# A change to a kernel

A Trainium2 kernel in raw Bass. Each change is traced through the code before it is run; then its result is given, and at the end why.

## The inputs

From the reference program:

~~~python
kernel_name = 'mk_adaln_d1_jaxref_r8_e04ca5'
~~~

The reference program's inputs, by name, type and shape:

~~~text
L0_attn_x: float32 [8, 256, 256]
L0_attn_qkv_w: float32 [768, 256]
L0_attn_proj_w: float32 [256, 256]
L0_attn_proj_b: float32 [256]
L0_ffn_gate_w: float32 [16, 256]
L0_ffn_w1: bfloat16 [16, 176, 256]
L0_ffn_w2: bfloat16 [16, 256, 176]
L0_ffn_w3: bfloat16 [16, 176, 256]
L0_ffn_sw1: bfloat16 [352, 256]
L0_ffn_sw2: bfloat16 [256, 352]
L0_ffn_sw3: bfloat16 [352, 256]
L0_c: float32 [8, 256]
L0_wmod: float32 [256, 1536]
~~~

## The kernel

This version passes the check below. Parts that the changes do not touch are left out, as marked.

~~~python
from contextlib import ExitStack
import concourse.bass as bass
import numpy as np
from concourse import mybir
F32 = mybir.dt.float32
I32 = mybir.dt.int32
BF16 = mybir.dt.bfloat16
ALU = mybir.AluOpType
ACT = mybir.ActivationFunctionType
AX = mybir.AxisListType
B, N, D = 8, 256, 256
T = B * N
P = 128
C = D // P
TT = T // P
U = N // P
HEADS, HD, WIN = 32, 8, 8
QB = 16
KB = 2 * QB
GH = 8
OC = GH * HD
G = D // OC
BL = P // QB
# ... lines 24 to 26 left out
E, I, SI, TOPK = 16, 176, 352, 2
IH = I // 2
SK = -(-SI // P)
PARTS = 3
PB = 32 * PARTS
NS = (T * TOPK + E * (P - 1)) // P
RING = 4
GT = 4
# ... lines 35 to 44 stand in the diff
for _n, _k in (("ident", P), ("window", QB), ("octets", KB), ("nhalf", 2), ("rev", E), ("lane", P), ("tile", NS),
               ("turn", TOPK * TT), ("row1", 1), ("one", E)):
# ... lines 47 to 49 left out
BCW = P + U * BL * QB + 2 * P
def build(nc, x, wqkvT, projT, proj_b, cT, wmod, gateT, w13T, w2T, sw13T, sw2T, cf, cb, out):
    ctx = ExitStack()
    with ctx:
        def sb(name, shape, dt=F32):
            return ctx.enter_context(nc.sbuf_tensor(name, shape, dt))
        def sem(name):
            return ctx.enter_context(nc.semaphore(name))
# ... lines 58 to 73 left out
        staged = first_region[:, :].bitcast(BF16)
# ... lines 75 to 77 left out
        last = Region(second_region)
# ... lines 79 to 81 left out
        early.at = C * T - 11 * D
        xs = sb("xs", [P, TT, D])
# ... lines 84 to 96 left out
        modb = sb("modb", [P, 2, 3 * D])
# ... lines 98 to 109 left out
        at = C * GH * N
# ... lines 111 to 114 left out
        S = region[:, at:at + 2048].rearrange("p (u h q) -> p u h q", u=U, h=GH)
        PT = region[:, at + 2048:at + 4096].rearrange("p (u h q) -> p u h q", u=U, h=GH)
        vbd = region[:, at + 4096:at + 8192].rearrange("p (b o f) -> p b o f", o=G, f=OC)
        vbd_h = region[:, at + 4096:at + 8192].rearrange("p (b m h) -> p b m h", m=KB, h=GH)
# ... lines 119 to 125 left out
        h2 = sb("h2", [P, U, D])
        hx = sb("hx", [P, TT, D])
        gws = sb("gws", [P, C, E])
        zeros = sb("zeros", [P, D])
# ... lines 130 to 136 stand in the diff
        rtop = sb("rtop", [P, TOPK, TT])
        gatew = sb("gatew", [P, TOPK, TT])
        den = sb("den", [P, TT])
        have = sb("have", [P, E])
        tiles_of = sb("tiles_of", [P, ROUNDS + 1, E])
        behind = sb("behind", [P, ROUNDS + 1, E])
        apart = sb("apart", [P, 5, E])
        cnti = sb("cnti", [P, E], I32)
        pos = sb("pos", [P, TOPK * TT])
        posi = sb("posi", [P, 3, TOPK * TT], I32)
# ... lines 147 to 150 left out
        lane_oh = [xT[:, k, 0:T // 2].bitcast(BF16).rearrange("p (t l) -> p t l", l=P) for k in range(TOPK)]
        tile_oh = late.take("k s", (TOPK * TT, NS,), BF16)
# ... lines 153 to 160 stand in the diff
        rT = last.take("j c t", (2, C, P,))
        act_s = last.take("j w", (2, I,))
# ... lines 163 to 172 left out
        before = cbt[:, BCW - 2 * P:BCW - P]
        onesb = cbt[:, BCW - P:BCW]
        addmask = cbt[:, P:P + U * BL * QB].rearrange("p (u b t) -> p u b t", u=U, t=QB)
# ... lines 176 to 182 stand in the diff
        MB = [M[u][:, 0:C * P].rearrange("p (c t) -> p c t", c=C) for u in range(U)]
# ... lines 184 to 189 left out
        def UP(s):
            k = s % UPS
            return bank[k // 2][:, (k % 2) * 512:(k % 2) * 512 + 2 * I]
        RTP = bank[1][:, 512:512 + C * P]
        def HT(s):
# ... lines 195 to 202 stand in the diff
        hslots_t = hslots.rearrange("(s p) d -> p s d", p=P)
        yrows = nc.dram_tensor("yrows", [TOPK * T, D], F32, kind="Internal").ap()
        l2_st, l2_mv, l2_ve, l2_rs, l2_xn, l2_mu, l2_h = (sem("l2_" + n) for n in (
            "st", "mv", "ve", "rs", "xn", "mu", "h"))
# ... lines 207 to 214 stand in the diff
        ld_pb = sem("ld_pb")
        rT_p, rT_s, yo_s = (sem(n) for n in ("rT_p", "rT_s", "yo_s"))
        fetch = [sem(f"fetch{k}") for k in range(RING)]
        put = [sem(f"put{k}") for k in range(RING)]
        ld_y = [sem(f"ld_y{k}") for k in range(B)]
        f_a, f_b, f_c, f_d = (sem("f_" + n) for n in "abcd")
        ld_c, ld_w = (sem("ld_" + n) for n in ("c", "w"))
        ld_x = [sem(f"ld_x{k}") for k in range(B)]
        ld_wm = [sem(f"ld_wm{k}") for k in range(3)]
        mod_c = sem("mod_c")
        c_exp, c_den, c_inv, c_silu = (sem("c_" + n) for n in ("exp", "den", "inv", "silu"))
        mod_p, mod_r, g_sgn, g_abs, g_fin, modT_p, modT_s, mod_st, mod_ld, ld_gb = (sem(n) for n in (
            "mod_p", "mod_r", "g_sgn", "g_abs", "g_fin", "modT_p", "modT_s", "mod_st", "mod_ld", "ld_gb"))
        pads, v_z, q_e, v_w, v_e, pb_s = (sem(n) for n in ("pads", "v_z", "q_e", "v_w", "v_e", "pb_s"))
        ln_st, ln_mv, ln_ve, ln_rs, ln_xn = (sem("ln_" + n) for n in ("st", "mv", "ve", "rs", "xn"))
# ... lines 230 to 237 stand in the diff
            if not (isinstance(v, int) and v <= 0):
                eng.wait_ge(s, v)
# ... lines 240 to 249 stand in the diff
            sp.dma_start(cts[:, :, :], cT.rearrange("(c p) b -> p c b", p=P)).then_inc(ld_c, 16)
            wmod_t = wmod.rearrange("(c p) n -> p c n", p=P)
            def load_wmod(k):
                sp.dma_start(wms[:, :, k * 512:(k + 1) * 512], wmod_t[:, :, k * 512:(k + 1) * 512]).then_inc(ld_wm[k], 16)
            def load_x(b):
                sp.dma_start(xs[:, U * b:U * b + U, :], x_t[:, U * b:U * b + U, :]).then_inc(ld_x[b], 16)
# ... lines 256 to 260 left out
            sp.wait_ge(pads, 4)
            for k in range(2):
                for r in (0, WIN + N):
                    sp.dma_start(vd[k, r:r + WIN], vbd[0:WIN, 0].rearrange("p o f -> p (o f)")).then_inc(v_z, 16)
            def spread_q(b):
                wait(sp, q_s, b + 1)
                wait(sp, s_p, U * b)
                for h in range(GH):
                    sp.dma_start(qbd[h:P:GH, :, h, :], qT[h:P:GH, :, :]).then_inc(q_e, 16)
# ... lines 270 to 285 left out
            sp.wait_ge(v_z, 16 * 4)
            values_out(0)
            sp.wait_ge(g_fin, 1)
            sp.dma_start(moddram, modrow[:, :]).then_inc(mod_st, 16)
            values_in(0)
            load_x(2)
            sp.wait_ge(mod_st, 16)
# ... lines 293 to 302 left out
            sp.dma_start(gbb[:, :, :], bass.AP(moddram.tensor, moddram.offset + 5 * D,
                                               [[0, P], [6 * D, B], [1, D]])).then_inc(ld_gb, 16)
            def load_rows(s):
# ... lines 306 to 312 stand in the diff
                load_rows(s)
            y_t = yrows.rearrange("(k b u p) d -> b p k u d", k=TOPK, u=U, p=P)
            sp.wait_ge(y_p, NS)
            for k in range(RING):
                sp.wait_ge(put[k], 16 * len(range(k, NS, RING)))
            for b in range(B):
                for k in range(TOPK):
                    sp.dma_start(yk[:, k, U * b:U * b + U, :], y_t[b, :, k]).then_inc(ld_y[b], 16)
            out_t = out.rearrange("(b u p) d -> b p u d", u=U, p=P)
            for b in range(B):
                sp.wait_ge(f_d, b + 1)
                sp.dma_start(out_t[b], xs[:, U * b:U * b + U, :]).then_inc(st_out, 16)
            sp.wait_ge(st_out, 16 * B)
        @block.gpsimd
        def _(gp):
            gp.memset(pb[:, :], 0.0).then_inc(pads, 1)
            gp.memset(kT[:, :, :], 0.0).then_inc(pads, 1)
            gp.wait_ge(c_silu, 1)
# ... lines 331 to 336 stand in the diff
            gp.memset(tiles_of[:, 0], 0.0)
            gp.memset(behind[:, 0], 0.0)
            gp.memset(apart[:, 4], 0.0).then_inc(pads, 1)
            def load_shared():
                gp.dma_start(sw13[:, :, :], sw13T).then_inc(ld_sw, 16)
                gp.dma_start(sw2[:, :, :], sw2T).then_inc(ld_sw, 16)
            def load_second(k):
                for e in range(0, E, E // 2):
                    gp.dma_start(w2[:, k, e:e + E // 2, :], w2T[:, k, e:e + E // 2, :]).then_inc(ld_w2, 16)
            gp.wait_ge(ld_w, 64)
            def rstd1(b):
                wait(gp, ln_ve, b + 1)
                gp.tensor_tensor(rstd[:, :], ve[:, :], nhalf, ALU.pow).then_inc(ln_rs, 1)
            def rstd2(b):
                wait(gp, l2_ve, b + 1)
                gp.tensor_tensor(rstd2s[:, :], ve2[:, :], nhalf, ALU.pow).then_inc(l2_rs, 1)
            def modulated(b):
                wait(gp, l2_xn, b + 1)
                wait(gp, mod_ld, 16 * (b + 1))
                gp.tensor_tensor(h2[:, :, :], h2[:, :, :],
                                 modb[:, b % 2, 2 * D:3 * D].unsqueeze(1).to_broadcast([P, U, D]), ALU.mult).then_inc(l2_mu, 1)
# ... lines 358 to 396 stand in the diff
                wait(gp, yo_s, s + 1)
                gp.indirect_dma_start(yrows, bass.IndirectOffsetOnAxis(ap=sloti[:, s:s + 1], axis=0),
                                      yo[:, s % RING, :], None, bounds_check=TOPK * T - 1,
                                      oob_is_err=False).then_inc(put[s % RING], 16)
            for s in range(NS):
                give(s)
            for b in range(B):
                gp.wait_ge(f_b, b + 1)
                v = yk[:, 0, U * b:U * b + U, :]
                gp.tensor_tensor(v, v, gbb[:, b, :].unsqueeze(1).to_broadcast([P, U, D]),
                                 ALU.mult).then_inc(f_c, 1)
        @block.scalar
        def _(act):
# ... lines 410 to 441 left out
            def turned_h(b):
                wait(act, xT_p, b + 1)
                if b == 0:
                    act.wait_ge(mod_st, 16)
                for u in range(U):
                    t = U * b + u
                    last = act.activation(xT[:, :, t * P:(t + 1) * P], MB[u], ACT.Copy)
                last.then_inc(xT_s, 1)
            def gate_exp(b):
                wait(act, lg_p, b + 1)
                act.activation(score[:, U * b:U * b + U, :], LG, ACT.Exp, scale=-1.0).then_inc(lg_s, 1)
            def exponent(it, u):
                n = U * it + u
                wait(act, pt_p, n + 1)
                wait(act, z_p, n - U + 1)
                act.activation(PT[:, u].rearrange("p h q -> p (h q)"), SP[u][:, :], ACT.Exp).then_inc(pt_s, 1)
            def main(it, first, after):
# ... lines 459 to 465 left out
                if after:
                    keep_v(it + 1)
# ... lines 468 to 476 stand in the diff
                    act.wait_ge(mod_p, 3)
                    act.dma_start(staged[:, :], w13T[:, 0:STAGE]).then_inc(ld_ew, 16)
# ... lines 479 to 483 left out
            def silu_g(n):
                p = SI - (SK - 1) * P if n % SK == SK - 1 else P
                wait(act, su_p, n + 1)
                wait(act, su_m, n - 1)
                act.activation(act_g[0:p, n % 2, :], SA(n)[0:p], ACT.Silu).then_inc(su_s, 1)
            w13f = region[:, 0:C * E * SI]
            def widen(at, n, k, of):
                m = n // of
# ... lines 492 to 510 stand in the diff
            def silu(s):
                wait(act, up_p, s + 1)
                wait(act, hid_s, s - 1)
# ... lines 514 to 518 left out
            def result(s):
                wait(act, y_p, s + 1)
                wait(act, put[s % RING], 16 * (s // RING))
                act.activation(yo[:, s % RING, :], YP(s), ACT.Copy).then_inc(yo_s, 1)
            silu(0)
            silu(1)
            for s in range(NS):
                turned_hidden(s)
                if s + 2 < NS:
                    silu(s + 2)
# ... lines 529 to 540 stand in the diff
                for u in range(U):
# ... lines 542 to 548 left out
                dve.tensor_scalar(ve[:, :], mv[:, :, 1], EPS, None, ALU.add).then_inc(ln_ve, 1)
# ... lines 550 to 591 left out
            def by_window(it, u):
                n = U * it + u
                wait(dve, s_p, n + 1)
                wait(dve, pt_p, n - U + 1)
                dve.tensor_tensor(S[:, u].rearrange("p h (b t) -> p h b t", t=QB),
                                  SP[u][:, :].rearrange("p (b h t) -> p h b t", b=BL, h=GH),
                                  window.unsqueeze(1).unsqueeze(1).to_broadcast([P, GH, BL, QB]), ALU.mult).then_inc(s_m, 1)
            def less_maximum(it, u):
# ... lines 600 to 602 left out
                dve.tensor_reduce(mx[:, u], sv, AX.X, ALU.max).then_inc(s_mx, 1)
                wait(dve, s_mx, n + 1)
                dve.tensor_tensor(S[:, u].rearrange("p h (o j) -> p (h o) j", j=KB), sv,
# ... lines 606 to 615 stand in the diff
                n = U * it + u
                wait(dve, pr_p, n + 1)
                wait(dve, mod_ld, 16 * (it + 1))
                dve.tensor_tensor(ao[:, u], SP[u][:, 512:512 + D], modb[:, it % 2, 0:D], ALU.mult).then_inc(ga_s, 1)
                wait(dve, ga_s, n + 1)
                dve.tensor_tensor(xs[:, n, :], xs[:, n, :], ao[:, u], ALU.add).then_inc(x1_s, 1)
            def ln2_stats(it):
                wait(dve, x1_s, U * it + U)
# ... lines 624 to 631 left out
                dve.tensor_scalar(ve2[:, :], mv2[:, :, 1], EPS, None, ALU.add).then_inc(l2_ve, 1)
            def ln2_apply(it):
                wait(dve, l2_rs, it + 1)
                wait(dve, l2_h, it)
# ... lines 636 to 638 left out
                last.then_inc(l2_xn, 1)
            links = [0]
            def link(ins):
# ... lines 642 to 679 stand in the diff
                link(dve.tensor_tensor(new, tiles_of[:, r + 1], tiles_of[:, r], ALU.subtract))
# ... lines 681 to 727 stand in the diff
                dve.wait_ge(pb_s, 2 * k - 1)
# ... lines 729 to 736 left out
                last.then_inc(pb_s, 1)
# ... lines 738 to 751 stand in the diff
                link(dve.tensor_scalar(posi[:, 1], posi[:, 0], P - 1, None, ALU.bitwise_and))
# ... lines 753 to 759 stand in the diff
                link(dve.tensor_tensor(tile_oh[:, :, :], tileno.unsqueeze(1).to_broadcast([P, TK, NS]),
                                       posf[:, 1].unsqueeze(2).to_broadcast([P, TK, NS]), ALU.is_equal))
                dve.tensor_tensor(val[:, :, 0], tile_oh[:, :, :], turn.unsqueeze(2).to_broadcast([P, TK, NS]), ALU.mult)
# ... lines 763 to 768 stand in the diff
                link(dve.tensor_scalar(slot[:, 3], slot[:, 1], 0.0, float(NONE), ALU.is_equal, ALU.mult))
                dve.scalar_tensor_tensor(sloti[:, :], slot[:, 2], -1.0, slot[:, 3], ALU.add, ALU.add).then_inc(who_s, 1)
            def times_b(n):
                p = SI - (SK - 1) * P if n % SK == SK - 1 else P
                g, f = divmod(n, SK)
                wait(dve, su_s, n + 1)
                wait(dve, sy_p, GT * (g - 1))
                dve.tensor_tensor(hid_g[0:p, g % 2, f, :], act_g[0:p, n % 2, :], SB(n)[0:p], ALU.mult).then_inc(su_m, 1)
            def base(t):
                wait(dve, sy_p, t + 1)
                dve.tensor_tensor(yg[:, t % 2, :], YP(t), gbb[:, t // U, :], ALU.mult).then_inc(sy_s, 1)
                wait(dve, sy_s, t + 1)
                dve.tensor_tensor(xs[:, t, :], xs[:, t, :], yg[:, t % 2, :], ALU.add).then_inc(sh_s, 1)
            def bases(g):
                for t in range(GT * g, GT * g + GT):
                    base(t)
# ... lines 785 to 819 stand in the diff
                dve.tensor_copy(rT[:, s % 2].rearrange("p c t -> p (c t)"), RTP).then_inc(rT_s, 1)
            def hidden(s):
                wait(dve, silu_s, s + 1)
                wait(dve, ht_p, s - 1)
                dve.tensor_tensor(hid[:, s % 2, :], act_s[:, s % 2, :], UP(s)[:, I:2 * I], ALU.mult).then_inc(hid_s, 1)
            def finish(b):
                dve.wait_ge(f_c, b + 1)
                v = xs[:, U * b:U * b + U, :]
                dve.tensor_tensor(v, v, yk[:, 0, U * b:U * b + U, :], ALU.add).then_inc(f_d, 1)
            rows_turned(0)
            rows_turned(1)
            hidden(0)
            rows_turned(2)
            for s in range(NS):
                if s + 1 < NS:
# ... lines 835 to 850 stand in the diff
            def modulate(j):
                pe.wait_ge(ld_wm[j], 16)
                o = bank[j // 2][0:B, (j % 2) * 512:(j % 2 + 1) * 512]
# ... lines 854 to 862 left out
            def turn_x(b):
                wait(pe, ln_xn, b + 1)
                wait(pe, k_s, b)
                wait(pe, xT_s, b - 2)
                wait(pe, lg_s, b - 2)
# ... lines 868 to 917 left out
            def turn_p(it, u):
# ... lines 919 to 921 left out
                last.then_inc(pt_p, 1)
            def times_v(it, u):
                n = U * it + u
# ... lines 925 to 943 stand in the diff
                wait(pe, o_s, n + 1)
# ... lines 945 to 950 left out
                last.then_inc(pr_p, 1)
            def turn_h(b):
                wait(pe, l2_h, b + 1)
                wait(pe, k_s, min(b + 3, B))
# ... lines 955 to 960 stand in the diff
                last.then_inc(xT_p, 1)
            def gate(b):
# ... lines 963 to 968 left out
                        last = pe.matmul(LG[:, u], xT[:, c, t * P:(t + 1) * P], gws[:, c, :], start=c == 0, stop=c == C - 1)
# ... lines 970 to 986 stand in the diff
                turn_p(it, 0)
# ... lines 988 to 995 stand in the diff
                    make_v(it + 1)
# ... lines 997 to 1017 left out
            def up_shared(n):
                g, f = divmod(n, SK)
                p = SI - (SK - 1) * P if f == SK - 1 else P
                wait(pe, su_m, n - 1)
                for half, o in enumerate((SA(n), SB(n))):
                    for c in range(C):
                        last = pe.matmul(o[0:p], sw13[:, c, half * SI + f * P:half * SI + f * P + p],
                                         xT[:, c, g * GT * P:(g + 1) * GT * P], start=c == 0, stop=c == C - 1)
                last.then_inc(su_p, 1)
            def down_shared(g):
                wait(pe, su_m, SK * (g + 1))
                for i in range(GT):
                    wait(pe, sy_s, GT * g + i - 1)
                    for f in range(SK):
                        p = SI - (SK - 1) * P if f == SK - 1 else P
                        last = pe.matmul(YP(i), hid_g[0:p, g % 2, f, i * P:(i + 1) * P], sw2[0:p, f, :],
                                         start=f == 0, stop=f == SK - 1)
                    last.then_inc(sy_p, 1)
            def sitters():
                pe.wait_ge(val_s, 1)
                for k in range(TOPK * TT):
                    last = pe.matmul(sitting, lane_oh[k // TT][:, k % TT, :], val[:, k].rearrange("p v s -> p (v s)"),
                                     start=k == 0, stop=k == TOPK * TT - 1)
                last.then_inc(slot_p, 1)
            pe.wait_ge(ld_sw, 32)
# ... lines 1043 to 1067 stand in the diff
                for c in range(C):
                    last = pe.transpose(RTP[:, c * P:(c + 1) * P], rows[:, s % RING, c * P:(c + 1) * P], ident)
                last.then_inc(rT_p, 1)
            held = [pe.alloc_register(f"expert_of_tile{k}") for k in range(RING)]
# ... lines 1072 to 1079 stand in the diff
                wait(pe, rT_s, s + 1)
                wait(pe, hid_s, s - UPS + 1)
# ... lines 1082 to 1085 left out
            def turn_hidden(s):
                wait(pe, hid_s, s + 1)
# ... lines 1088 to 1091 left out
            def down(s):
                wait(pe, ht_s, s + 1)
                wait(pe, yo_s, s - 1)
                for k in range(2):
# ... lines 1096 to 1103 stand in the diff
            load_experts(0)
            turn_rows(1)
# ... lines 1106 to 1108 left out
            for s in range(NS):
                turn_hidden(s)
                if s + 2 < NS:
                    if (s + 2) % RING == 0:
                        load_experts((s + 2) // RING)
                    up(s + 2)
# ... lines 1115 to 1122 stand in the diff
    import ml_dtypes
    import concourse.bacc as bacc
# ... lines 1125 to 1148 left out
    cb[:, P:P + U * BL * QB] = np.tile(np.where(ok, 0.0, -1e30).reshape(KB, -1), (G, 1))
# ... lines 1150 to 1183 left out
~~~

## The check

Each version is built for the chip and then run in the instruction-level simulator with its race detector on. The run must end, and the outputs must be finite and agree with the reference within bounds. A version can fail by a data race, a semaphore race, a deadlock, NaN or inf, wrong values, a read of memory that it has not written, or a refusal by the build. The simulator fills memory that was never written with NaN and refuses most reads of bytes that still belong to an earlier tile.

## Change 1, to the kernel above

~~~diff
--- before.py
+++ after.py
@@ -35,10 +35,11 @@
 GROUPS = TT // GT
 STAGE = 2 * C * 6 * D
 REST = C * E * SI - STAGE
-RB = 2
-RT = RB * U
-ROUNDS = B // RB
-ZEROED = 3
+ROUND = (0, TT - 3 * U, TT)
+ROUNDS = len(ROUND) - 1
+MOST = max(z - a for a, z in zip(ROUND, ROUND[1:]))
+ZEROED = 6
+AHEAD = 2
 NONE = 8192
 FC = {}
 _w = 0
@@ -130,7 +131,7 @@
         sw13 = sb("sw13", [P, C, 2 * SI])
         sw2 = sb("sw2", [P, SK, D])
         score = sb("score", [P, TT, E])
-        cand = sb("cand", [P, RT, E])
+        cand = sb("cand", [P, MOST, E])
         oh = sb("oh", [P, TOPK, TT, E])
         ohb = sb("ohb", [P, TT + 1, E], BF16)
         top = sb("top", [P, TOPK, TT])
@@ -153,8 +154,6 @@
         val = late.take("k v s", (TOPK * TT, 2, NS,), BF16)
         owner = late.take("s e", (NS, E,))
         slot = sb("slot", [P, 4, NS])
-        rank = sb("rank", [P, RT, E])
-        near = sb("near", [P, RT, E])
         sloti = sb("sloti", [P, NS], I32)
         expert = sb("expert", [P, NS + 2], I32)
         rows = last.take("j d", (RING, D,))
@@ -176,7 +175,7 @@
         bank = [ctx.enter_context(nc.psum_tensor(f"bank{i}", [P, 1024], F32)) for i in range(4)]
         SP = [bank[0], bank[1]]
         ZP = [bank[2][:, u * 512:u * 512 + D].rearrange("p (c t) -> p c t", c=C) for u in range(U)]
-        SM = [SP[u][:, 0:D].rearrange("p (c t) -> p c t", c=C) for u in range(U)]
+        SM = [bank[2][:, u * 512 + D:u * 512 + 2 * D].rearrange("p (c t) -> p c t", c=C) for u in range(U)]
         M0 = bank[3][:, 0:512]
         M1 = bank[3][:, 512:1024]
         M = [M0, M1]
@@ -195,8 +194,8 @@
             return bank[2][0:IH, (s % 2) * 512:(s % 2) * 512 + 2 * P].rearrange("p (k t) -> p k t", t=P)
         def YP(s):
             return bank[3][:, (s % 2) * 512:(s % 2) * 512 + D]
-        ranks = bank[2][:, 768:768 + (RT + 1) * E]
-        sitting = bank[2][:, 0:2 * NS]
+        ranks = M0[:, C * P:C * P + (MOST + 1) * E]
+        sitting = bank[2][:, 512:512 + 2 * NS]
         vd = nc.dram_tensor("vd", [2, PADN, D], F32, kind="Internal").ap()
         moddram = nc.dram_tensor("moddram", [B, 6 * D], F32, kind="Internal").ap()
         hslots = nc.dram_tensor("hslots", [NS * P, D], F32, kind="Internal").ap()
@@ -207,8 +206,8 @@
         xT_p, xT_s, lg_p, lg_s = (sem(n) for n in ("xT_p", "xT_s", "lg_p", "lg_s"))
         ld_g, ld_sw, ld_w2, ld_ew, w_s = (sem(n) for n in ("ld_g", "ld_sw", "ld_w2", "ld_ew", "w_s"))
         su_p, su_s, su_m, sy_p, sy_s, sh_s = (sem("s" + n) for n in ("u_p", "u_s", "u_m", "y_p", "y_s", "h_s"))
-        rt, ohb_s, rank_p, rank_s, pos_s, row_w = (sem(n) for n in (
-            "rt", "ohb_s", "rank_p", "rank_s", "pos_s", "row_w"))
+        rt, ohb_s, rank_p, rank_s, pos_s, gate_s, row_w = (sem(n) for n in (
+            "rt", "ohb_s", "rank_p", "rank_s", "pos_s", "gate_s", "row_w"))
         row_z = sem("row_z")
         val_s, slot_p, who_s, exp_s = (sem(n) for n in ("val_s", "slot_p", "who_s", "exp_s"))
         up_p, silu_s, hid_s, ht_p, ht_s, y_p = (sem("m_" + n) for n in ("up", "silu", "hid", "ht", "hts", "y"))
@@ -230,8 +229,8 @@
         hT_p, hT_s, q_p, q_s, k_p, k_s, v_p, v_s = (sem(n) for n in (
             "hT_p", "hT_s", "q_p", "q_s", "k_p", "k_s", "v_p", "v_s"))
         s_p, s_m, st_p, s_mx, s_sub = (sem("s_" + n) for n in ("p", "m", "t", "mx", "sub"))
-        pt_p, pt_s, sm_p, z_p, z_r, o_s, pr_p, ga_s, x1_s = (sem(n) for n in (
-            "pt_p", "pt_s", "sm_p", "z_p", "z_r", "o_s", "pr_p", "ga_s", "x1_s"))
+        pt_p, pt_s, z_p, z_r, o_s, pr_p, ga_s, x1_s = (sem(n) for n in (
+            "pt_p", "pt_s", "z_p", "z_r", "o_s", "pr_p", "ga_s", "x1_s"))
         st_out = sem("st_out")
         block = ctx.enter_context(nc.Block())
         def wait(eng, s, v):
@@ -240,10 +239,6 @@
         def over(main):
             for it in range(B):
                 main(it, it == 0, min(2, B - 1 - it))
-        def round_at(it):
-            return (it - 3) // 2 if it >= 3 and it % 2 == 1 else None
-        def rounds_by(it):
-            return max(0, (it - 1) // 2)
         x_t = x.rearrange("(t p) d -> p t d", p=P)
         @block.sync
         def _(sp):
@@ -306,7 +301,7 @@
                 if s == 0:
                     sp.wait_ge(row_w, 16 * TOPK * TT)
                 if s == 0:
-                    sp.wait_ge(sy_p, TT)
+                    sp.wait_ge(su_m, SK * AHEAD)
                 wait(sp, rT_p, s - RING + 1)
                 sp.dma_start(rows[:, s % RING, :], hslots[P * s:P * s + P]).then_inc(fetch[s % RING], 16)
             for s in range(NS):
@@ -331,6 +326,7 @@
             gp.memset(qbd, 0.0).then_inc(pads, 1)
             gp.memset(vbd, 0.0).then_inc(pads, 1)
             gp.memset(ones_row[:, :], 1.0)
+            gp.memset(ohb[:, :, :], 0.0).then_inc(pads, 1)
             gp.memset(zeros[:, :], 0.0).then_inc(pads, 1)
             gp.memset(expert[:, :], 0)
             gp.memset(have[:, :], 0.0)
@@ -358,39 +354,35 @@
                 wait(gp, l2_mu, b + 1)
                 gp.tensor_tensor(hx[:, U * b:U * b + U, :], h2[:, :, :],
                                  modb[:, b % 2, D:2 * D].unsqueeze(1).to_broadcast([P, U, D]), ALU.add).then_inc(l2_h, 1)
-            def place_rows(i):
-                r, q = divmod(i, TOPK * RT)
-                k, t = divmod(q, RT)
+            def place_rows(r, i):
                 if i == 0:
-                    gp.wait_ge(row_z, 16 * ZEROED)
-                wait(gp, pos_s, r + 1)
-                at = posi[:, 0, k * TT + r * RT + t:k * TT + r * RT + t + 1]
-                gp.indirect_dma_start(hslots, bass.IndirectOffsetOnAxis(ap=at, axis=0),
-                                      hx[:, r * RT + t, :], None).then_inc(row_w, 16)
+                    gp.wait_ge(pos_s, r + 1)
+                k, t = divmod(i, ROUND[r + 1] - ROUND[r])
+                t += ROUND[r]
+                gp.indirect_dma_start(hslots, bass.IndirectOffsetOnAxis(ap=posi[:, 0, k * TT + t:k * TT + t + 1], axis=0),
+                                      hx[:, t, :], None).then_inc(row_w, 16)
             def main(it, first, after):
-                i = (it - 3) * TOPK * U
                 if not first:
                     modulated(it - 1)
-                if i >= 0:
-                    place_rows(i)
                 if after > 1:
                     rstd1(it + 2)
                 if it == 0:
                     load_shared()
                 elif it < 3:
                     load_second(it - 1)
-                if i >= 0:
-                    place_rows(i + 1)
-                    place_rows(i + 2)
+                if after == 0:
+                    gp.wait_ge(row_z, 16 * ZEROED)
+                    for i in range(FIRST):
+                        place_rows(0, i)
                 rstd2(it)
-                if i >= 0:
-                    place_rows(i + 3)
+            FIRST = 4
             rstd1(0)
             rstd1(1)
             over(main)
-            modulated(B - 1)
-            for i in range((B - 3) * TOPK * U, B * TOPK * U):
-                place_rows(i)
+            for i in range(FIRST, TOPK * ROUND[1]):
+                place_rows(0, i)
+            for i in range(TOPK * (ROUND[2] - ROUND[1])):
+                place_rows(1, i)
             def give(s):
                 if s == 0:
                     gp.wait_ge(who_s, 2)
@@ -468,9 +460,9 @@
                 if not first:
                     turned_h(it - 1)
                     gate_exp(it - 1)
+                if it == 0:
+                    act.wait_ge(pads, 7)
                 if it < ZEROED:
-                    if it == 0:
-                        act.wait_ge(pads, 6)
                     a, z = it * NS // ZEROED, (it + 1) * NS // ZEROED
                     act.dma_start(hslots_t[:, a:z], zeros[:, :].unsqueeze(1).to_broadcast([P, z - a, D])).then_inc(row_z, 16)
                 if it == 1:
@@ -492,19 +484,17 @@
                 act.activation(w13f[:, at + k * m:at + (k + 1) * m], staged[:, k * m:(k + 1) * m],
                                ACT.Copy).then_inc(w_s, 1)
             silu_g(0)
+            turned_h(B - 1)
             silu_g(1)
-            turned_h(B - 1)
             gate_exp(B - 1)
             silu_g(2)
             act.wait_ge(z_p, TT)
             act.wait_ge(ld_ew, 16)
-            for n in range(3, SK * GROUPS):
+            for n in range(3, SK * AHEAD):
                 silu_g(n)
-                if n < 7:
-                    widen(0, STAGE, n - 3, 4)
-                if n == 7:
-                    act.wait_ge(w_s, 4)
-                    act.dma_start(staged[:, 0:REST], w13T[:, STAGE:]).then_inc(ld_ew, 16)
+                widen(0, STAGE, n - 3, 3)
+            act.wait_ge(w_s, 3)
+            act.dma_start(staged[:, 0:REST], w13T[:, STAGE:]).then_inc(ld_ew, 16)
             act.wait_ge(ld_ew, 32)
             for k in range(4):
                 widen(STAGE, REST, k, 4)
@@ -529,12 +519,20 @@
                 if s > 0:
                     result(s - 1)
             result(NS - 1)
-            for b in range(B):
+            def scaled_y(b):
                 act.wait_ge(ld_y[b], 16 * TOPK)
+                if b == 0:
+                    act.wait_ge(gate_s, 1)
                 for u in range(U):
                     last = act.activation(yk[:, 0, U * b + u], yk[:, 0, U * b + u], ACT.Copy,
                                           scale=gatew[:, 0, U * b + u:U * b + u + 1])
                 last.then_inc(f_a, 1)
+            for n in range(SK * AHEAD, SK * GROUPS):
+                silu_g(n)
+                if n >= SK * AHEAD + 2:
+                    scaled_y(n - SK * AHEAD - 2)
+            for b in range(SK * (GROUPS - AHEAD) - 2, B):
+                scaled_y(b)
         @block.vector
         def _(dve):
             def stats(xt, k):
@@ -606,10 +604,9 @@
                                   mx[:, u, :].unsqueeze(2).to_broadcast([P, NBLK, KB]), ALU.subtract).then_inc(s_sub, 1)
             def over_sum(it, u):
                 n = U * it + u
-                wait(dve, sm_p, n + 1)
+                wait(dve, z_p, n + 1)
                 dve.reciprocal(rsum[:, u], SM[u]).then_inc(z_r, 1)
                 wait(dve, z_r, n + 1)
-                wait(dve, z_p, n + 1)
                 wait(dve, pr_p, n - U + 1)
                 dve.tensor_tensor(OT[:, u], ZP[u], rsum[:, u], ALU.mult).then_inc(o_s, 1)
             def residual(it, u):
@@ -642,38 +639,36 @@
                 links[0] += 1
                 ins.then_inc(rt, 1)
                 dve.wait_ge(rt, links[0])
-            TK = TOPK * TT
-            def pick(k, a, z):
+            def chances(r):
+                a, z = ROUND[r], ROUND[r + 1]
+                dve.wait_ge(lg_s, z // U)
+                link(dve.tensor_scalar(score[:, a:z], score[:, a:z], 1.0, None, ALU.add))
+                link(dve.reciprocal(score[:, a:z], score[:, a:z]))
+            def pick(k, r):
+                a, z = ROUND[r], ROUND[r + 1]
                 n = [P, z - a, E]
+                left = cand[:, 0:z - a]
                 revb = rev.unsqueeze(1).to_broadcast(n)
                 link(dve.tensor_reduce(top[:, k, a:z], score[:, a:z], AX.X, ALU.max))
-                link(dve.tensor_tensor(cand[:, :, :], score[:, a:z], top[:, k, a:z].unsqueeze(2).to_broadcast(n),
-                                       ALU.is_equal))
-                link(dve.tensor_tensor(cand[:, :, :], cand[:, :, :], revb, ALU.mult))
-                link(dve.tensor_reduce(rtop[:, k, a:z], cand[:, :, :], AX.X, ALU.max))
+                link(dve.tensor_tensor(left, score[:, a:z], top[:, k, a:z].unsqueeze(2).to_broadcast(n), ALU.is_equal))
+                link(dve.tensor_tensor(left, left, revb, ALU.mult))
+                link(dve.tensor_reduce(rtop[:, k, a:z], left, AX.X, ALU.max))
                 link(dve.tensor_tensor(oh[:, k, a:z], rtop[:, k, a:z].unsqueeze(2).to_broadcast(n), revb, ALU.is_equal))
                 if k == 0:
                     link(dve.scalar_tensor_tensor(score[:, a:z], oh[:, 0, a:z], -2.0, score[:, a:z], ALU.mult, ALU.add))
-            def choose(r):
-                a, z = r * RT, (r + 1) * RT
-                dve.wait_ge(lg_s, RB * (r + 1))
-                link(dve.tensor_scalar(score[:, a:z], score[:, a:z], 1.0, None, ALU.add))
-                link(dve.reciprocal(score[:, a:z], score[:, a:z]))
-                for k in range(TOPK):
-                    pick(k, a, z)
+            def chosen(r):
+                a, z = ROUND[r], ROUND[r + 1]
                 dve.tensor_tensor(ohb[:, a:z, :], oh[:, 0, a:z], oh[:, 1, a:z], ALU.add).then_inc(ohb_s, 1)
             def ranked(r):
-                if r == 0:
-                    dve.wait_ge(pads, 6)
+                a, z = ROUND[r], ROUND[r + 1]
+                n = z - a
                 dve.wait_ge(rank_p, r + 1)
-                link(dve.tensor_tensor(rank[:, :, :], ranks[:, 0:RT * E].rearrange("p (t e) -> p t e", e=E),
-                                       have[:, :].unsqueeze(1).to_broadcast([P, RT, E]), ALU.add))
-                dve.tensor_tensor(have[:, :], have[:, :], ranks[:, RT * E:(RT + 1) * E], ALU.add).then_inc(rank_s, 1)
+                link(dve.tensor_tensor(score[:, a:z], ranks[:, 0:n * E].rearrange("p (t e) -> p t e", e=E),
+                                       have[:, :].unsqueeze(1).to_broadcast([P, n, E]), ALU.add))
+                dve.tensor_tensor(have[:, :], have[:, :], ranks[:, n * E:(n + 1) * E], ALU.add).then_inc(rank_s, 1)
                 dve.wait_ge(rank_s, r + 1)
-            def placed(r):
-                a, z = r * RT, (r + 1) * RT
-                n = [P, RT, E]
-                new, shift, diff, keep, last_shift = (apart[:, q] for q in range(5))
+            new, shift, diff, keep, last_shift = (apart[:, q] for q in range(5))
+            def new_tiles(r):
                 link(dve.tensor_scalar(cnti[:, :], have[:, :], float(P - 1), None, ALU.add))
                 link(dve.tensor_scalar(cnti[:, :], cnti[:, :], P.bit_length() - 1, None, ALU.arith_shift_right))
                 link(dve.tensor_copy(tiles_of[:, r + 1], cnti[:, :]))
@@ -681,47 +676,59 @@
                 link(dve.tensor_tensor_scan(behind[:, r + 1], one, new, behind[:, r, E - 1:E], ALU.mult, ALU.add))
                 link(dve.tensor_tensor(shift, behind[:, r + 1], tiles_of[:, r + 1], ALU.subtract))
                 link(dve.tensor_tensor(diff, last_shift, shift, ALU.subtract))
-                link(dve.scalar_tensor_tensor(near[:, :, :], rank[:, :, :], 1.0 / P,
+            def placed(r):
+                a, z = ROUND[r], ROUND[r + 1]
+                n = [P, z - a, E]
+                rank, near = score[:, a:z], cand[:, 0:z - a]
+                link(dve.scalar_tensor_tensor(near, rank, 1.0 / P,
                                               tiles_of[:, r].unsqueeze(1).to_broadcast(n), ALU.mult, ALU.is_lt))
-                link(dve.tensor_tensor(near[:, :, :], near[:, :, :], diff.unsqueeze(1).to_broadcast(n), ALU.mult))
-                link(dve.tensor_tensor(near[:, :, :], near[:, :, :], shift.unsqueeze(1).to_broadcast(n), ALU.add))
-                link(dve.scalar_tensor_tensor(near[:, :, :], near[:, :, :], float(P), rank[:, :, :], ALU.mult, ALU.add))
+                link(dve.tensor_tensor(near, near, diff.unsqueeze(1).to_broadcast(n), ALU.mult))
+                link(dve.tensor_tensor(near, near, shift.unsqueeze(1).to_broadcast(n), ALU.add))
+                link(dve.scalar_tensor_tensor(near, near, float(P), rank, ALU.mult, ALU.add))
                 link(dve.tensor_tensor(oh[:, :, a:z], oh[:, :, a:z],
-                                       near[:, :, :].unsqueeze(1).to_broadcast([P, TOPK, RT, E]), ALU.mult))
+                                       near.unsqueeze(1).to_broadcast([P, TOPK, z - a, E]), ALU.mult))
                 pos_r = pos[:, :].rearrange("p (k t) -> p k t", k=TOPK)[:, :, a:z]
                 link(dve.tensor_reduce(pos_r, oh[:, :, a:z], AX.X, ALU.add))
                 dve.tensor_copy(posi[:, 0].rearrange("p (k t) -> p k t", k=TOPK)[:, :, a:z], pos_r).then_inc(pos_s, 1)
                 link(dve.scalar_tensor_tensor(keep, new, 0.0, diff, ALU.is_gt, ALU.mult))
                 link(dve.tensor_tensor(last_shift, last_shift, keep, ALU.subtract))
-            def gates():
-                link(dve.tensor_tensor(den[:, :], top[:, 0], top[:, 1], ALU.add))
-                link(dve.reciprocal(den[:, :], den[:, :]))
-                dve.tensor_tensor(gatew[:, :, :], top[:, :, :], den[:, :].unsqueeze(1).to_broadcast([P, TOPK, TT]),
-                                  ALU.mult)
             def main(it, first, after):
+                if after == 0:
+                    ranked(0)
                 less_maximum(it, 0)
                 by_window(it, 1)
-                r = round_at(it)
                 if not first:
                     ln2_apply(it - 1)
-                if r is not None:
-                    choose(r)
                 less_maximum(it, 1)
                 if after > 1:
                     ln1_stats(it + 2)
-                if r is not None:
-                    ranked(r)
+                elif after == 1:
+                    chances(0)
+                    pick(0, 0)
+                else:
+                    new_tiles(0)
                 over_sum(it, 0)
-                if r is not None:
-                    placed(r)
                 if after > 1:
                     ln1_apply(it + 2)
+                elif after == 1:
+                    pick(1, 0)
+                    chosen(0)
+                else:
+                    placed(0)
                 residual(it, 0)
                 over_sum(it, 1)
                 if after:
                     by_window(it + 1, 0)
                 residual(it, 1)
                 ln2_stats(it)
+            def modulated(b):
+                dve.wait_ge(l2_xn, b + 1)
+                dve.wait_ge(mod_ld, 16 * (b + 1))
+                dve.tensor_tensor(h2[:, :, :], h2[:, :, :],
+                                  modb[:, b % 2, 2 * D:3 * D].unsqueeze(1).to_broadcast([P, U, D]), ALU.mult).then_inc(l2_mu, 1)
+                dve.wait_ge(l2_mu, b + 1)
+                dve.tensor_tensor(hx[:, U * b:U * b + U, :], h2[:, :, :],
+                                  modb[:, b % 2, D:2 * D].unsqueeze(1).to_broadcast([P, U, D]), ALU.add).then_inc(l2_h, 1)
             dve.wait_ge(ld_pb, 16 * PARTS)
             dve.tensor_copy(pb3[:, :], pb[:, :]).then_inc(pb_s, 1)
             for k in range(1, PARTS):
@@ -738,14 +745,20 @@
             by_window(0, 0)
             over(main)
             ln2_apply(B - 1)
+            modulated(B - 1)
+            TK = TOPK * TT
+            def gates():
+                link(dve.tensor_tensor(den[:, :], top[:, 0], top[:, 1], ALU.add))
+                link(dve.reciprocal(den[:, :], den[:, :]))
+                dve.tensor_tensor(gatew[:, :, :], top[:, :, :], den[:, :].unsqueeze(1).to_broadcast([P, TOPK, TT]),
+                                  ALU.mult).then_inc(gate_s, 1)
             def owners(r):
                 link(dve.tensor_tensor(owner[:, :, :], tileno.unsqueeze(2).to_broadcast([P, NS, E]),
                                        behind[:, r + 1].unsqueeze(1).to_broadcast([P, NS, E]), ALU.is_ge))
-                link(dve.tensor_reduce(slot[:, 2 + r % 2], owner[:, :, :], AX.X, ALU.add))
-                if r > 0:
-                    link(dve.tensor_tensor(slot[:, 2 + r % 2], slot[:, 2], slot[:, 3], ALU.add))
+                link(dve.tensor_reduce(slot[:, 2 + r], owner[:, :, :], AX.X, ALU.add))
             def owned():
-                link(dve.tensor_copy(expert[:, 1:NS + 1], slot[:, 2 + (ROUNDS - 1) % 2]))
+                link(dve.tensor_tensor(slot[:, 2], slot[:, 2], slot[:, 3], ALU.add))
+                link(dve.tensor_copy(expert[:, 1:NS + 1], slot[:, 2]))
                 dve.tensor_scalar(expert[:, 1:NS + 1], expert[:, 1:NS + 1], E - 1, None, ALU.bitwise_and).then_inc(exp_s, 1)
             def lanes():
                 dve.wait_ge(pos_s, ROUNDS)
@@ -753,7 +766,7 @@
                 link(dve.tensor_scalar(posi[:, 2], posi[:, 0], P.bit_length() - 1, None, ALU.arith_shift_right))
                 link(dve.tensor_copy(posf[:, :, :], posi[:, 1:3]))
             def lane_onehot(k):
-                wait(dve, su_p, SK * GROUPS // 2)
+                wait(dve, su_p, SK * AHEAD)
                 dve.tensor_tensor(lane_oh[k], lane.unsqueeze(1).to_broadcast([P, TT, P]),
                                   posf[:, 0, k * TT:(k + 1) * TT].unsqueeze(2).to_broadcast([P, TT, P]), ALU.is_equal)
             def tile_onehot():
@@ -763,6 +776,7 @@
                 dve.tensor_scalar(val[:, :, 1], tile_oh[:, :, :], row1, None, ALU.mult).then_inc(val_s, 1)
             def who():
                 dve.wait_ge(slot_p, 1)
+                dve.wait_ge(exp_s, 1)
                 dve.tensor_copy(slot[:, 0:2], sitting.rearrange("p (k s) -> p k s", k=2)).then_inc(who_s, 1)
                 dve.wait_ge(who_s, 1)
                 link(dve.scalar_tensor_tensor(slot[:, 2], slot[:, 0], float(P), slot[:, 1], ALU.mult, ALU.add))
@@ -785,35 +799,28 @@
             dve.wait_ge(ld_gb, 16)
             times_b(0)
             times_b(1)
+            chances(1)
+            pick(0, 1)
+            pick(1, 1)
+            chosen(1)
             times_b(2)
-            choose(ROUNDS - 1)
+            ranked(1)
+            new_tiles(1)
+            placed(1)
             times_b(3)
-            ranked(ROUNDS - 1)
-            placed(ROUNDS - 1)
+            owners(0)
+            owners(1)
+            owned()
             times_b(4)
             lanes()
+            gates()
             times_b(5)
             bases(0)
-            times_b(6)
-            owners(0)
+            lane_onehot(0)
             bases(1)
-            times_b(7)
-            owners(1)
-            lane_onehot(0)
-            times_b(8)
             lane_onehot(1)
-            times_b(9)
-            bases(2)
-            owners(2)
-            times_b(10)
-            owners(3)
-            owned()
             tile_onehot()
-            times_b(11)
-            bases(3)
-            dve.wait_ge(exp_s, 1)
             who()
-            gates()
             def rows_turned(s):
                 wait(dve, rT_p, s + 1)
                 wait(dve, up_p, s - 1)
@@ -835,16 +842,45 @@
                     hidden(s + 1)
                 if s + 3 < NS:
                     rows_turned(s + 3)
-            for b in range(B):
+            def combine(b):
                 dve.wait_ge(f_a, b + 1)
                 for u in range(U):
                     k = U * b + u
                     last = dve.scalar_tensor_tensor(yk[:, 0, k], yk[:, 1, k], gatew[:, 1, k:k + 1], yk[:, 0, k],
                                                     ALU.mult, ALU.add)
                 last.then_inc(f_b, 1)
-                if b:
-                    finish(b - 1)
-            finish(B - 1)
+            for k in range(RING):
+                dve.wait_ge(put[k], 16 * len(range(k, NS, RING)))
+            times_b(6)
+            times_b(7)
+            times_b(8)
+            combine(0)
+            times_b(9)
+            combine(1)
+            finish(0)
+            times_b(10)
+            combine(2)
+            finish(1)
+            times_b(11)
+            combine(3)
+            finish(2)
+            combine(4)
+            finish(3)
+            base(8)
+            base(9)
+            combine(5)
+            base(10)
+            base(11)
+            finish(4)
+            combine(6)
+            finish(5)
+            base(12)
+            combine(7)
+            base(13)
+            finish(6)
+            base(14)
+            base(15)
+            finish(7)
         @block.tensor
         def _(pe):
             pe.wait_ge(c_silu, 1)
@@ -925,19 +961,16 @@
                 wait(pe, pt_s, n + 1)
                 wait(pe, v_e, 16 * G * (it + 1))
                 wait(pe, o_s, n - U + 1)
+                for b in range(BL):
+                    for h in range(GH):
+                        r, c = h % G, h // G
+                        pe.matmul(ZP[u][KB * r:KB * (r + 1), c, b * QB:(b + 1) * QB],
+                                  vbd_h[:, BL * u + b, :, h], PT[:, u, h, b * QB:(b + 1) * QB],
+                                  start=True, stop=True, skip_group_check=True)
                 for h in range(GH):
                     r, c = h % G, h // G
                     last = pe.matmul(SM[u][KB * r:KB * (r + 1), c, :], octets, PT[:, u, h, :],
                                      start=True, stop=True, skip_group_check=True)
-                last.then_inc(sm_p, 1)
-                if u == 1:
-                    wait(pe, rank_s, rounds_by(it))
-                for b in range(BL):
-                    for h in range(GH):
-                        r, c = h % G, h // G
-                        last = pe.matmul(ZP[u][KB * r:KB * (r + 1), c, b * QB:(b + 1) * QB],
-                                         vbd_h[:, BL * u + b, :, h], PT[:, u, h, b * QB:(b + 1) * QB],
-                                         start=True, stop=True, skip_group_check=True)
                 last.then_inc(z_p, 1)
             def project(it, u):
                 n = U * it + u
@@ -955,6 +988,7 @@
                 wait(pe, v_s, min(b + 3, B))
                 wait(pe, xT_s, b)
                 wait(pe, lg_s, b)
+                wait(pe, rank_s, b - B + 3 if b < B - 1 else 0)
                 for u in range(U):
                     for c in range(C):
                         last = pe.transpose(MB[u][:, c, :], hx[:, U * b + u, c * P:(c + 1) * P], ident)
@@ -970,17 +1004,21 @@
                 last.then_inc(lg_p, 1)
             def count(r):
                 pe.wait_ge(ohb_s, r + 1)
-                a = r * RT
-                pe.matmul(ranks[:, 0:RT * E], before, ohb[:, a:a + RT, :].rearrange("p t e -> p (t e)"),
+                pe.wait_ge(k_s, B)
+                a, z = ROUND[r], ROUND[r + 1]
+                n = z - a
+                pe.matmul(ranks[:, 0:n * E], before, ohb[:, a:z, :].rearrange("p t e -> p (t e)"),
                           start=True, stop=False, skip_group_check=True)
-                for t in range(RT):
-                    last = pe.matmul(ranks[:, (t + 1) * E:(RT + 1) * E].rearrange("p (t e) -> p t e", e=E), onesb,
-                                     ohb[:, a + t, :].unsqueeze(1).to_broadcast([P, RT - t, E]), start=False,
-                                     stop=t == RT - 1, skip_group_check=True)
+                for t in range(n):
+                    last = pe.matmul(ranks[:, (t + 1) * E:(n + 1) * E].rearrange("p (t e) -> p t e", e=E), onesb,
+                                     ohb[:, a + t, :].unsqueeze(1).to_broadcast([P, n - t, E]), start=False,
+                                     stop=t == n - 1, skip_group_check=True)
                 last.then_inc(rank_p, 1)
             def main(it, first, after):
                 if after:
                     turn_x(it + 1)
+                else:
+                    count(0)
                 scores(it, 1)
                 if after:
                     make_q(it + 1)
@@ -988,8 +1026,6 @@
                 turn_s(it, 1)
                 if after:
                     make_k(it + 1)
-                if round_at(it) is not None:
-                    count(round_at(it))
                 times_v(it, 0)
                 turn_p(it, 1)
                 if after:
@@ -1043,25 +1079,18 @@
             pe.wait_ge(ga_s, TT)
             up_shared(0)
             up_shared(1)
-            up_shared(2)
             turn_h(B - 1)
             gate(B - 1)
+            up_shared(2)
+            count(1)
             up_shared(3)
             up_shared(4)
-            count(ROUNDS - 1)
             up_shared(5)
             pe.wait_ge(lg_s, B)
-            down_shared(0)
-            up_shared(6)
-            down_shared(1)
-            up_shared(7)
-            up_shared(8)
-            up_shared(9)
-            down_shared(2)
-            up_shared(10)
-            up_shared(11)
+            pe.wait_ge(rank_s, ROUNDS)
+            for g in range(AHEAD):
+                down_shared(g)
             sitters()
-            down_shared(3)
             def turn_rows(s):
                 wait(pe, fetch[s % RING], 16 * (s // RING + 1))
                 wait(pe, rT_s, s)
@@ -1072,8 +1101,7 @@
             later = [pe.alloc_register(f"expert_of_late_tile{k}") for k in range(RING)]
             experts = [None] * NS
             def load_experts(i):
-                regs = (held, later)[i % 2]
-                regs = regs[:NS - RING * i]
+                regs = (held, later)[i % 2][:NS - RING * i]
                 pe.reg_load(regs, expert[0:1, 1 + RING * i:1 + RING * i + len(regs)])
                 experts[RING * i:RING * i + len(regs)] = [pe.snap(r, min_val=0, max_val=E - 1) for r in regs]
             def up(s):
@@ -1096,8 +1124,8 @@
                     last = pe.matmul(YP(s), hT2[0:IH, s % 2, k, :], w2[:, k, bass.ds(experts[s], 1), :],
                                      start=k == 0, stop=k == 1)
                 last.then_inc(y_p, 1)
-            pe.wait_ge(su_m, SK * GROUPS)
-            pe.wait_ge(w_s, 8)
+            pe.wait_ge(su_m, SK * AHEAD)
+            pe.wait_ge(w_s, 7)
             pe.wait_ge(ld_w2, 64)
             pe.wait_ge(exp_s, 1)
             turn_rows(0)
@@ -1115,8 +1143,14 @@
                 if s + 3 < NS:
                     turn_rows(s + 3)
                 if s == 0:
-                    pe.wait_ge(sh_s, TT)
+                    pe.wait_ge(sh_s, GT * AHEAD)
                 down(s)
+            pe.wait_ge(hid_s, NS)
+            for n in range(SK * AHEAD, SK * GROUPS):
+                up_shared(n)
+            pe.wait_ge(yo_s, NS)
+            for g in range(AHEAD, GROUPS):
+                down_shared(g)
 _OUT = (B, N, D)
 def kernel(**inputs):
     import numpy as np
~~~

### Trace

1. Hunks in order.
 - Constants: ROUND=(0,10,16), ROUNDS=2, MOST=10, ZEROED=6, AHEAD=2.
 - Buffers: `cand` grows, `rank` and `near` go and become views of `score` and `cand`.
 - PSUM: `SM` moves into `bank[2]` beside `ZP`, `ranks` into `M0[256:432]`, `sitting` to `bank[2][512:606]`.
 - Semaphores: `gate_s` new, `sm_p` removed.
 - sp: `load_rows(0)` waits `su_m` 6.
 - gp: memset of `ohb`, new `place_rows` order, `modulated(7)` leaves.
 - ACT: `pads` 7, six zeroing DMAs, three first `widen`s, late `silu_g` mixed with `scaled_y`.
 - DVE: two rounds, `modulated(7)`, `combine`/`base`/`finish` interleaved.
 - PE: merged `times_v`, `count(0)` in main(7), `count(1)` after `gate(7)`, shared groups 2 and 3 after the routed tiles.

2. Pads. Increments in gp order: pb 1, kT 2, qbd 3, vbd 4, ohb 5, zeros 6, apart 7. sp's wait for 4 still covers `vbd`. DVE lost `dve.wait_ge(pads, 6)`; are `have`, `tiles_of`, `behind`, `apart` and `ohb` ordered before DVE touches them? `chances(0)` waits `lg_s` 5, and ACT raises it in `gate_exp`, after its own `pads` 7 wait in main(0). The chain reaches DVE in main(6), before `chosen(0)` and `ranked(0)`.

3. Zeroing. NS=47. Slices are 0-7, 7-15, 15-23, 23-31, 31-39, 39-47, all of `hslots_t`. gp waits `row_z` 96, the full total, before any scatter.

4. Attention sums. `ZP[u]` takes columns 0-255 of a 512-column bank and `SM[u]` takes 256-511. Every matmul has start and stop set, so the cleared bits do not matter; the Trainium skill's PSUM page says only bits, not data, are cleared. `z_p` follows the last SM matmul, and DVE reads both after it. The next write to that bank waits `o_s` n-1, which comes after the reciprocal's `z_r`. `u=0` and `u=1` are different banks. ACT's rewrite of PT waits `z_p`, which now follows both readers.

5. `count(0)` at main(7) writes M0. Who may still read M0? `turn_h(5)` waits `k_s` and `v_s` at 8, so it stands after `make_v(7)` in main(6), and `gate(5)` reads xT after that copy. DVE reads `ranks` in `ranked(0)`; `turn_h(6)` waits `rank_s` 6-8+3=1. For b=5 the value is 0, before the count. The place of `LG` is left out; `ohb_s` 1 implies only `lg_s` 5, so a LG inside M0 would be exposed, but nothing printed puts it there. For `count(1)`, `chances(1)` has waited `lg_s` 8.

6. Count arithmetic. n=10: the first matmul writes 160 columns and clears the bank's bits; ones-matmuls cover blocks t+1..10. Block 10 is overwritten once, then accumulated. 176 columns end at 432, below 512. `down_shared` writes M0 after `rank_s` 2.

7. Does main(7) lock? DVE starts with `ranked(0)`, needing `rank_p` 1; PE needs `ohb_s` 1, raised in DVE main(6), and `k_s` 8 from main(6). gp main(7) finishes `modulated(6)` before blocking on `pos_s` 1, which `placed(0)` gives in DVE main(7). `rstd2(7)` is needed only by `ln2_apply(7)`. No cycle.

8. `l2_mu` and `l2_h` now have two incrementing engines. gp gives 1 to 7. DVE's `ln2_apply(7)` waits `l2_h` 7, which follows gp's seventh `l2_mu`, so the eighth increments are ordered. `h2` has the same protection. hx tiles 14 and 15 are written before `l2_h` 8.

9. Scatters. Round 0: i=0..19, t=i%10. Round 1: i=0..11, t=10..15. `pos_s` 1 chains through `lg_s` 5, `xT_p` and `l2_h` 5, so hx 0-9 is complete; `pos_s` 2 covers the rest. Total 32 increments of 16, matching `TOPK * TT`. DVE writes posi columns 10-15 of each k while round 0's DMAs read 0-9: disjoint.

10. Aliases. `ranked` overwrites `score[a:z]` only after both picks of that round; ACT writes other batches' columns. `near` uses `cand` between the rounds' picks, with `link` after each operation. `owners(0)` and `owners(1)` write slots 2 and 3, then `owned` adds them; round-1 tiles give 16+e, and masking by 15 gives e. `who` waits `exp_s` before reusing slot 2. Whether `owner` lies over something still live at its earlier place rests on unprinted lines.

11. First shared phase. PE: up 0, 1, `turn_h(7)`, gate, up 2, count, up 3, 4, 5. DVE: `times_b` 0, 1, then the routing. ACT's `turned_h(7)` follows `silu_g(0)`, and `silu_g(2)` needs `su_m` 1. Every wait is satisfied earlier. Widening: 6144/3=2048 per piece, three plus four increments, and PE waits `w_s` 7.

12. Overwrites of xT. `lane_oh` takes tokens 0-1023, exactly groups 0 and 1, after `su_p` 6. Groups 2 and 3 read 1024-2047, untouched. `sitting` shares a bank with HT(1) and the old ZP[1]; `ga_s` 16 is before it, and `hidden(0)` after `who` lets HT start.

13. Does `su_m` 6 suffice for the row fetch, where `sy_p` 16 was waited? The layout is left out. `rows` is 1024 words, the size of `act_g` for two parities of 512 columns, and `su_m` 6 frees `act_g`. An overlap with `hid_g` would be exposed to `down_shared`, but the printed wait on every `put` before `times_b(6)` fits `hid_g` sharing with `yo`, whose first write follows `down_shared` on PE. No printed overlap contradicts this.

14. Late phase. PE waits `hid_s` 47, freeing UP and RTP, then up 6..11. `down_shared` waits `yo_s` 47, freeing YP. ACT: silu 6, 7, 8, y0, 9, y1, 10, y2, 11, y3, then y4-y7: all eight. `silu_g(11)` needs `su_m` 10, given by `times_b(9)` before `combine(1)`. `times_b(6)` needs `sy_p` 4, `times_b(9)` needs 8, both given. `down_shared(2)` at i=2 needs `sy_s` 9 from `base(8)`; DVE reaches it after `times_b(11)`, all of whose up-matmuls precede on PE.

15. Output sums. Bases 0-7 finish batches 0-3 early. Bases 8/9, 10/11, 12/13, 14/15 each precede finish 4, 5, 6, 7. sp stores after `f_d`. `gatew` reaches ACT by `gate_s` and returns to DVE through `f_a`. `yk` loads begin after `y_p` 47, as xT's second half is still read; its address is not printed.

16. Every printed chain closes. The riskiest new access is the row fetch beside the unfinished shared expert, closed by `sp.wait_ge(su_m, SK*AHEAD)` if `rows` lies over `act_g`; next is `count(0)` in M0, closed by `wait(pe, rank_s, ...)`. The residue is unseen layout, so the forecast is a pass.

Verdict before the run: it passes the check (chance of passing: 77 in 100).

### Result

The version failed with a data race.

~~~text
RaceCondition: Single-core race (core 0)
READ(xs) without proper synchronization with prior op WRITE(xs) which is DVE instruction #482, but this READ is only synchronized with DVE instructions through #481.
Prior Instruction I-2515 : DVE TensorTensor wait:S[sy_s]>=12 out=[dt.float32@xs_set+2816:[[4096, 128], [1, 256]]] in=[dt.float32@xs_set+2816:[[4096, 128], [1, 256]], dt.float32@second_region_set+4352:[[7680, 128], [1, 256]]] op=AluOpType.add  update:S[sh_s]++1
Current Instruction I-2522 : DVE TensorTensor wait:S[f_c]>=6 out=[dt.float32@xs_set+2560:[[4096, 128], [1, 512]]] in=[dt.float32@xs_set+2560:[[4096, 128], [1, 512]], dt.float32@region_set+2560:[[12288, 128], [1, 512]]] op=AluOpType.add  update:S[f_d]++1
~~~

## Trying a fix

The READ, I-2522, is `finish(5)`: it waits `f_c` 6 and reads `xs` from 2560, 512 elements, tiles 10 and 11. The WRITE, #482 (I-2515), is the add of `base(11)` at 2816, tile 11, raising `sh_s` to 12. Its own wait for `sy_s` 12 covers only DVE work through #481, the multiply. The change places only `finish(4)` and `combine(6)` between, and neither waits for that add. `finish(4)` escapes because `base(10)` waits `sy_s` 11 after `base(9)`. The slip recurs: `finish(6)` follows `base(13)`, and `finish(7)` follows `base(15)`. Program order is not completion; `finish(b)` must wait for the adds of both its tiles, `sh_s` at U * b + U. A wait inside `finish` mends all three and keeps the interleaving.

~~~diff
--- before.py
+++ after.py
@@ -831,4 +831,5 @@
                 dve.tensor_tensor(hid[:, s % 2, :], act_s[:, s % 2, :], UP(s)[:, I:2 * I], ALU.mult).then_inc(hid_s, 1)
             def finish(b):
+                dve.wait_ge(sh_s, U * b + U)
                 dve.wait_ge(f_c, b + 1)
                 v = xs[:, U * b:U * b + U, :]
~~~

`base(t)` raises `sh_s` to t + 1, so batches 4 to 7 need 10, 12, 14 and 16, each already issued ahead of its `finish`; batches 0 to 3 need at most the 8 of the first phase. No lock can follow. For `finish(4)` the increments 11 and 12 are uncounted, but they come after the counted ones through the `sy_s` waits. The remaining risk is a second fault in the last few instructions, which the stop hid. Chance of passing: 90 in 100.

The patched version passed the check.

The pass shows that the check finds no further fault beyond those that the patch mends; the patched version was not run on a chip. The patch cures the fault and keeps the interleaving. The missing waits before `finish(6)` and `finish(7)` rest on the code, since the first run stopped at `finish(5)` and no run tested them alone. For `finish(0)` to `finish(3)` the wait asks for at most 8, which the first phase has already supplied.

## Why change 1 failed

The rule, from the message, is that DVE issue order alone does not order a read after a write. The Trainium skill's Vector engine page likewise asks for a semaphore.

In the kernel before the change every `base` preceded every `combine`. The `f_c` wait leads back through `f_b` to a `combine` issued after all the adds, so it covered them.

Chip harm is unclear: that page measures stale back-to-back reads but says one intervening DVE operation removes them. `finish(4)` and the two operations of `combine(6)` intervene before `finish(5)`. None intervenes before `finish(6)` or `finish(7)`.

The trace in hindsight. Step 15 went wrong: "Bases 8/9, 10/11, 12/13, 14/15 each precede finish 4, 5, 6, 7." That is issue order on DVE, and it was taken as completion although the kernel itself writes `wait(dve, sy_s, t + 1)` between the two operations of `base`. No semaphore was named for `xs`.

Following `f_c` 6 back through `f_b` 6 to `combine(5)`, and seeing `base(10)` and `base(11)` listed after it, shows the gap. `f_c` 7 and 8 likewise do not cover the adds of their batches' tiles. The `sy_s` wait inside the second `base` of each pair covers the add of the first, so `base(13)` and `base(15)` are left uncovered; the patched version waits for `sh_s` 14 and 16 there.

Step 16's "Every printed chain closes" is therefore false, and its riskiest access was the wrong one. Step 13's size for `act_g` was inferred, not printed.

To carry over. When a change interleaves loops on one VectorE queue that formerly ran one after the other, trace the waits that stand before each read back to the instructions that raised their semaphores, and check that for at least one of them the last write of the same bytes was issued no later than the instruction that the wait leads back to. Of the starting engine's own work, a cross-engine handshake covers only what was issued up to its start.
